# A change to a kernel

A Trainium2 kernel in Tile for eight cores. Each change is traced through the code before it is run; then its result is given, and at the end why.

## The inputs

From the reference program:

~~~python
kernel_name = 'mk_macaron_d1_jaxref_r8_10ee32'
~~~

The reference program's inputs, by name, type and shape, before any split over the cores:

~~~text
L0_attn_x: bfloat16 [8, 512, 128]
L0_attn_Wq: bfloat16 [128, 1024]
L0_attn_Wk: bfloat16 [128, 1024]
L0_attn_Wv: bfloat16 [128, 1024]
L0_attn_Wo: bfloat16 [1024, 128]
L0_attn_bo: bfloat16 [128]
L0_ffn_switch_w: bfloat16 [128, 8]
L0_ffn_switch_b: bfloat16 [8]
L0_ffn_w1: bfloat16 [8, 128, 512]
L0_ffn_b1: bfloat16 [8, 512]
L0_ffn_w2: bfloat16 [8, 512, 128]
L0_ffn_b2: bfloat16 [8, 128]
~~~

## The kernel

This version passes the check below.

~~~python
import numpy as np
import ml_dtypes
import concourse.bass as bass
import concourse.tile as tile
from concourse import mybir
from concourse.libnrt import get_dma_mask_from_physical, logical_to_physical_core_id, CoreAddress
BF = mybir.dt.bfloat16
F32 = mybir.dt.float32
ALU = mybir.AluOpType
ACTF = mybir.ActivationFunctionType
AX = mybir.AxisListType
ENG = mybir.EngineType
def input_shard_spec():
    return {"L0_attn_x": (("core_a", "core_b", "hbm"), None, None)}
def _consts():
    bf = ml_dtypes.bfloat16
    f = 1.0 / 10000.0 ** (np.arange(0, 64, 2, dtype=np.float64) / 64)
    ang = np.arange(512)[None, :] * f[:, None]
    C = np.tile(np.cos(ang), (4, 1))
    S = np.tile(np.sin(ang), (4, 1))
    rope = np.stack([C, S], 1).astype(bf)
    return rope
def kernel(tc, ins, outs):
    nc = tc.nc
    out = outs[0]
    rope_np = _consts()
    rope_d = nc.inline_tensor(rope_np, name="c_rope")
    with (
        tc.sbuf_pool(name="const", bufs=1) as cp,
        tc.sbuf_pool(name="work", bufs=1) as wp,
        tc.sbuf_pool(name="dbl", bufs=2) as dp,
        tc.sbuf_pool(name="xep", bufs=6) as xp,
        tc.psum_pool(name="pbig", bufs=2) as pb,
        tc.psum_pool(name="pffn", bufs=2) as pf,
        tc.psum_pool(name="psml", bufs=2) as ps,
    ):
        xin = cp.tile([128, 4, 128], BF, name="xin")
        xv = ins["L0_attn_x"][0].rearrange("(i p) c -> p i c", p=128)
        nc.sync.dma_start(out=xin[:, 0:2], in_=xv[:, 0:2])
        nc.scalar.dma_start(out=xin[:, 2:4], in_=xv[:, 2:4])
        sw = cp.tile([128, 8], BF, name="sw")
        nc.sync.dma_start(out=sw[:], in_=ins["L0_ffn_switch_w"][:, :])
        small = cp.tile([128, 16], BF, name="small")
        nc.vector.memset(small[:], 0.0)
        nc.scalar.dma_start(out=small[0:1, 0:8], in_=ins["L0_ffn_switch_b"][:].rearrange("(o e) -> o e", o=1))
        idt = cp.tile([128, 128], BF, name="idt")
        nc.vector.memset(idt[:], 1.0)
        nc.gpsimd.affine_select(idt[:], idt[:], pattern=[[1, 128]], compare_op=ALU.is_equal, fill=0.0, base=0, channel_multiplier=-1)
        ident = idt[:]
        selt = cp.tile([128, 128], BF, name="selt")
        nc.vector.memset(selt[:], 0.0)
        nc.vector.memset(selt[0:1, :], 1.0)
        row0 = selt[:]
        w8t = cp.tile([128, 8], F32, name="w8t")
        nc.gpsimd.iota(w8t[:], pattern=[[-1, 8]], base=8, channel_multiplier=0, allow_small_or_imprecise_dtypes=True)
        w8 = w8t[:]
        w8pt = cp.tile([128, 1], F32, name="w8pt")
        nc.gpsimd.iota(w8pt[:], pattern=[[0, 1]], base=8, channel_multiplier=-1, allow_small_or_imprecise_dtypes=True)
        w8p = w8pt[:]
        mhalf = cp.tile([128, 2], F32, name="mhalf")
        nc.vector.memset(mhalf[:], -0.5)
        warm = cp.tile([128, 1], F32, name="warm")
        nc.vector.memset(warm[:], 0.0)
        nc.scalar.activation(warm[:], warm[:], ACTF.Gelu_apprx_tanh)
        w1 = cp.tile([128, 8, 512], BF, name="w1")
        w1v = ins["L0_ffn_w1"].rearrange("e c f -> c e f")
        for q in range(4):
            nc.sync.dma_start(out=w1[:, 2 * q:2 * q + 2, :], in_=w1v[:, 2 * q:2 * q + 2, :])
        b1 = cp.tile([128, 512], BF, name="b1")
        b2 = cp.tile([128, 128], BF, name="b2")
        nc.vector.memset(b1[:], 0.0)
        nc.vector.memset(b2[:], 0.0)
        nc.scalar.dma_start(out=b1[0:8, :], in_=ins["L0_ffn_b1"][:, :])
        nc.scalar.dma_start(out=b2[0:8, :], in_=ins["L0_ffn_b2"][:, :])
        w2 = cp.tile([128, 8, 4, 128], BF, name="w2")
        w2v = ins["L0_ffn_w2"].rearrange("e (p k) d -> p e k d", k=4)
        for q in range(2):
            nc.sync.dma_start(out=w2[:, 4 * q:4 * q + 4], in_=w2v[:, 4 * q:4 * q + 4])
        wqk = cp.tile([128, 2, 1024], BF, name="wqk")
        nc.sync.dma_start(out=wqk[:, 0, :], in_=ins["L0_attn_Wq"][:, :])
        nc.sync.dma_start(out=wqk[:, 1, :], in_=ins["L0_attn_Wk"][:, :])
        rope = cp.tile([128, 2, 512], BF, name="rope")
        nc.sync.dma_start(out=rope[:], in_=rope_d[:, :, :])
        wv = cp.tile([128, 1024], BF, name="wv")
        nc.sync.dma_start(out=wv[:], in_=ins["L0_attn_Wv"][:, :])
        wo = cp.tile([128, 8, 128], BF, name="wo")
        nc.sync.dma_start(out=wo[:], in_=ins["L0_attn_Wo"].rearrange("(k p) d -> p k d", p=128))
        bo = cp.tile([128, 128], BF, name="bo")
        nc.sync.dma_start(out=bo[:], in_=ins["L0_attn_bo"][:].rearrange("(o d) -> o d", o=1).broadcast_to([128, 128]))
        b2h = cp.tile([128, 128], BF, name="b2h")
        nc.gpsimd.tensor_scalar(b2h[:], b2[:], 0.5, None, op0=ALU.mult)
        recv = cp.tile([128, 8, 4, 128], BF, name="recv")
        vx = [cp.tile([128, 16, 65], BF, name=f"vx{i}") for i in range(4)]
        for i in range(4):
            nc.gpsimd.memset(vx[i][:, :, 64:65], 1.0)
        nc.gpsimd.memset(recv[:], 0.0)
        I32 = mybir.dt.int32
        def run(g):
            for _ in g:
                pass
        def layernorm(x, key, tag="s"):
            st = wp.tile([128, 2, 6], F32, name=f"st{key}")
            mv = wp.tile([128, 2, 2], F32, name=f"mv{key}")
            rs = wp.tile([128, 2], F32, name=f"rs{key}")
            xn = wp.tile([128, 2, 128], BF, name=f"xn{key}")
            for i in range(2):
                nc.vector.bn_stats(st[:, i, :], x[i])
                nc.vector.bn_aggr(mv[:, i, :], st[:, i, :])
            vv = wp.tile([128, 2], F32, name=f"vv{key}")
            nc.vector.tensor_scalar(vv[:], mv[:, :, 1], 1e-5, None, op0=ALU.add)
            nc.gpsimd.tensor_tensor(rs[:], vv[:], mhalf[:], op=ALU.pow)
            for i in range(2):
                nc.vector.tensor_scalar(xn[:, i, :], x[i], mv[:, i, 0:1], rs[:, i:i + 1], op0=ALU.subtract, op1=ALU.mult)
            tp = ps.tile([128, 2, 128], BF, name=f"tp{key}", tag=tag)
            for i in range(2):
                nc.tensor.transpose(tp[:, i, :], xn[:, i, :], ident)
            xnT = wp.tile([128, 2, 128], BF, name=f"xnT{key}")
            nc.vector.tensor_copy(xnT[:], tp[:])
            return xnT
        def ffn(x, xo, key, solo, st=None):
            st = {} if st is None else st
            xnT = layernorm(x, key)
            xnTf = xnT[:].rearrange("p i t -> p (i t)")
            yield
            lg = ps.tile([128, 2, 8], F32, name=f"lg{key}", tag="s")
            for i in range(2):
                nc.tensor.matmul(lg[:, i, :], lhsT=xnT[:, i, :], rhs=sw[:], start=True, stop=False)
                nc.tensor.matmul(lg[:, i, :], lhsT=row0, rhs=small[:, 0:8], start=False, stop=True)
            mx = wp.tile([128, 2], F32, name=f"mx{key}")
            nc.vector.tensor_reduce(mx[:], lg[:], axis=AX.X, op=ALU.max)
            v = wp.tile([128, 2, 8], F32, name=f"v{key}")
            for i in range(2):
                nc.vector.scalar_tensor_tensor(v[:, i, :], lg[:, i, :], mx[:, i:i + 1], w8, op0=ALU.is_equal, op1=ALU.mult)
            vm = wp.tile([128, 2], BF, name=f"vm{key}")
            nc.vector.tensor_reduce(vm[:], v[:], axis=AX.X, op=ALU.max)
            eb = ps.tile([128, 2, 128], F32, name=f"eb{key}", tag="s")
            for i in range(2):
                nc.tensor.matmul(eb[:, i, :], lhsT=vm[:, i:i + 1].broadcast_to([128, 128]), rhs=ident, start=True, stop=True)
            ebs = wp.tile([128, 256], BF, name=f"ebs{key}")
            nc.vector.tensor_copy(ebs[:], eb[:].rearrange("p i t -> p (i t)"))
            mT = wp.tile([128, 256], BF, name=f"mT{key}")
            nmx = wp.tile([128, 2], F32, name=f"nmx{key}")
            nc.vector.tensor_scalar(nmx[:], mx[:], -0.5, None, op0=ALU.mult)
            th = wp.tile([128, 2, 8], F32, name=f"th{key}")
            for i in range(2):
                nc.scalar.activation(th[:, i, :], lg[:, i, :], ACTF.Tanh, bias=nmx[:, i:i + 1], scale=0.5)
            td = wp.tile([128, 2, 8], F32, name=f"td{key}")
            nc.vector.tensor_scalar(td[:], th[:], -1.0, 1.0, op0=ALU.mult, op1=ALU.add)
            nc.vector.reciprocal(td[:], td[:])
            nc.vector.scalar_tensor_tensor(td[:], th[:], 1.0, td[:], op0=ALU.add, op1=ALU.mult)
            sm = wp.tile([128, 2], F32, name=f"sm{key}")
            nc.vector.tensor_reduce(sm[:], td[:], axis=AX.X, op=ALU.add)
            yield
            if solo:
                hb = pb.tile([128, 4, 256], F32, name=f"h{key}", tag="b")
                hh = [hb[:, 2 * u:2 * u + 2] for u in range(2)]
            else:
                hh = [pf.tile([128, 2, 256], F32, name=f"h{key}{u}", tag="f")[:] for u in range(2)]
            for ep in range(4):
                for u in range(2):
                    e = 2 * ep + u
                    xe = xp.tile([128, 256], BF, name=f"xe{key}{e}", tag="xe")
                    nc.vector.scalar_tensor_tensor(xe[:], ebs[:], float(8 - e), xnTf, op0=ALU.is_equal, op1=ALU.mult)
                    for k in range(4):
                        nc.tensor.matmul(hh[k // 2][:, k % 2, :], lhsT=w1[:, e, k::4], rhs=xe[:], start=(e == 0 and k % 2 == 0), stop=False, skip_group_check=True)
                yield
            nc.vector.tensor_scalar(mT[:], ebs[:], w8p, None, op0=ALU.is_equal)
            mTf = mT[:]
            for k in range(4):
                nc.tensor.matmul(hh[k // 2][:, k % 2, :], lhsT=b1[:, k::4], rhs=mTf, start=False, stop=True, skip_group_check=True)
            if not st:
                st["hs"] = wp.tile([128, 4, 256], BF, name=f"hs{key}")
                st["gm"] = wp.tile([128, 2, 8], F32, name=f"gm{key}")
                st["acc"] = wp.tile([128, 2, 128], F32, name=f"acc{key}")
            hs, gm, acc = st["hs"], st["gm"], st["acc"]
            for u in range(2):
                nc.scalar.activation(hs[:, 2 * u:2 * u + 2, :], hh[u], ACTF.Gelu_apprx_tanh)
            gt = wp.tile([128, 2], F32, name=f"gt{key}")
            nc.vector.reciprocal(gt[:], sm[:])
            gh = wp.tile([128, 2], F32, name=f"gh{key}")
            nc.vector.tensor_scalar(gh[:], gt[:], 0.5, None, op0=ALU.mult)
            vmf = wp.tile([128, 2], F32, name=f"vmf{key}")
            nc.vector.tensor_copy(vmf[:], vm[:])
            for i in range(2):
                nc.vector.tensor_scalar(gm[:, i, :], v[:, i, :], vmf[:, i:i + 1], gh[:, i:i + 1], op0=ALU.is_equal, op1=ALU.mult)
            bsel = ps.tile([128, 2, 128], F32, name=f"bs{key}", tag="s")
            for i in range(2):
                nc.tensor.matmul(bsel[:, i, :], lhsT=mT[:, 128 * i:128 * i + 128], rhs=b2h[:], start=True, stop=True)
            for i in range(2):
                nc.vector.scalar_tensor_tensor(acc[:, i, :], bsel[:, i, :], gt[:, i:i + 1], x[i], op0=ALU.mult, op1=ALU.add)
            yield
            for i in range(2):
                for half in range(2):
                    if solo and (key == "f0" or i == 1):
                        y = pb.tile([128, 2, 4, 128], F32, name=f"y{key}{i}{half}", tag="b")[:, 0]
                    else:
                        y = pf.tile([128, 4, 128], F32, name=f"y{key}{i}{half}", tag="f")[:]
                    for k in range(4):
                        nc.tensor.matmul(y, lhsT=hs[:, k, 128 * i:128 * i + 128],
                                         rhs=w2[:, 4 * half:4 * half + 4, k, :], start=(k == 0), stop=(k == 3))
                    for e in range(4 * half, 4 * half + 4):
                        dst = xo[i] if e == 7 else acc[:, i, :]
                        nc.vector.scalar_tensor_tensor(dst, y[:, e % 4, :], gm[:, i, e:e + 1], acc[:, i, :], op0=ALU.mult, op1=ALU.add)
                    yield
        rks = {}
        xbs = [cp.tile([128, 2, 128], F32, name=f"xb{h}") for h in range(2)]
        rct = cp.tile([128, 4, 16], F32, name="rct")
        def attn(x, xo, hf):
            aT = layernorm(x, f"a{hf}", "s")
            aTf = aT[:].rearrange("p i t -> p (i t)")
            xb = xbs[hf]
            for i in range(2):
                nc.gpsimd.tensor_tensor(xb[:, i, :], x[i], bo[:], op=ALU.add)
            at = [wp.tile([128, 1024], BF, name=f"at{hf}{i}") for i in range(2)]
            def proj(g):
                pq = pb.tile([128, 2, 2, 256], F32, name=f"pq{hf}{g}", tag="b")
                for z in range(2):
                    for par in range(2):
                        nc.tensor.matmul(pq[:, z, par, :], lhsT=wqk[:, z, 256 * g + par:256 * g + 256:2], rhs=aTf, start=True, stop=True)
                qs = dp.tile([128, 4, 256], BF, name=f"qs{hf}{g}", tag="qs")
                nc.scalar.copy(qs[:], pq[:].rearrange("p z a t -> p (z a) t"))
                t1 = dp.tile([128, 2, 2, 256], BF, name=f"t1{hf}{g}", tag="t1")
                t2 = dp.tile([128, 2, 2, 256], BF, name=f"t2{hf}{g}", tag="t2")
                Cb = rope[:, 0:1, 256 * hf:256 * hf + 256].broadcast_to([128, 4, 256])
                Sb = rope[:, 1:2, 256 * hf:256 * hf + 256].broadcast_to([128, 4, 256])
                nc.vector.tensor_tensor(t1[:].rearrange("p z a t -> p (z a) t"), qs[:], Cb, op=ALU.mult)
                nc.vector.tensor_tensor(t2[:].rearrange("p z a t -> p (z a) t"), qs[:], Sb, op=ALU.mult)
                r = wp.tile([128, 2, 2, 256], BF, name=f"r{hf}{g}")
                nc.vector.tensor_tensor(r[:, :, 0, :], t1[:, :, 0, :], t2[:, :, 1, :], op=ALU.subtract)
                (nc.gpsimd if g >= 2 else nc.vector).tensor_tensor(r[:, :, 1, :], t2[:, :, 0, :], t1[:, :, 1, :], op=ALU.add)
                rks[hf, g] = r
            def vproj(i):
                pv = pb.tile([128, 16, 64], F32, name=f"pv{hf}{i}", tag="b")
                for half in range(2):
                    nc.tensor.matmul(pv[:, 8 * half:8 * half + 8, :], lhsT=aT[:, i, :], rhs=wv[:, 512 * half:512 * half + 512], start=True, stop=True)
                nc.scalar.copy(vx[2 * hf + i][:, :, 0:64], pv[:])
            def scores(g):
                rq = rks[hf, g]
                loc = {}
                if hf == 0:
                    banks = [[(0, 0, 256), (1, 256, 128)]]
                else:
                    banks = [[(0, 0, 256), (1, 256, 256)], [(2, 0, 256), (3, 256, 128)]]
                for bi, bank in enumerate(banks):
                    w = sum(b[2] for b in bank)
                    scs = [pb.tile([128, 2, 512], F32, name=f"sc{hf}{g}{pr}{bi}", tag="b") for pr in range(2)]
                    for (j, off, n) in bank:
                        rk = rks[j // 2, g]
                        for par in range(2):
                            for hh in range(4):
                                hp = 32 * hh
                                nc.tensor.matmul(scs[hh // 2][:, hh % 2, off:off + n], lhsT=rk[hp:hp + 32, 1, par, 128 * (j % 2):128 * (j % 2) + 128],
                                                 rhs=rq[hp:hp + 32, 0, par, 256 - n:256], start=(par == 0), stop=(par == 1),
                                                 tile_position=(hp, 0))
                    for pr in range(2):
                        pt = dp.tile([128, 2, w], BF, name=f"pt{hf}{g}{pr}{bi}", tag=f"pt{pr}{bi}")
                        nc.scalar.activation(pt[:], scs[pr][:, :, 0:w], ACTF.Exp, scale=0.125)
                        for (j, off, n) in bank:
                            if j // 2 == hf:
                                nc.gpsimd.affine_select(pt[:, :, off:off + 128], pt[:, :, off:off + 128], pattern=[[0, 2], [1, 128]], compare_op=ALU.is_ge, fill=0.0, base=0, channel_multiplier=-1)
                            loc[pr, j] = (pt, off + n)
                return loc
            def pvout(g, loc):
                for i in range(2):
                    it = 2 * hf + i
                    o = ps.tile([128, 4, 65], F32, name=f"o{hf}{g}{i}", tag="s")
                    for hh in range(4):
                        for j in range(it + 1):
                            pt, e = loc[hh // 2, j]
                            c0 = e - 256 + 128 * i
                            nc.tensor.matmul(o[:, hh, :], lhsT=pt[:, hh % 2, c0:c0 + 128], rhs=vx[j][:, 4 * g + hh, :],
                                             start=(j == 0), stop=(j == it))
                    rc = rct[:, it, 4 * g:4 * g + 4]
                    nc.vector.reciprocal(rc, o[:, :, 64])
                    nc.vector.tensor_tensor(at[i][:, 256 * g:256 * g + 256].rearrange("p (h d) -> p h d", h=4), o[:, :, 0:64],
                                            rc.rearrange("p (h o) -> p h o", o=1).broadcast_to([128, 4, 64]), op=ALU.mult)
            yield
            proj(0)
            proj(1)
            yield
            prev = None
            for g in range(4):
                loc = scores(g)
                yield
                if g == 0:
                    vproj(0)
                    vproj(1)
                    yield
                if g + 2 < 4:
                    proj(g + 2)
                    yield
                if prev is not None:
                    pvout(g - 1, prev)
                    yield
                prev = loc
            pvout(3, prev)
            yield
            fin = [wout(at[i][:], xb[:, i, :], xo[i], f"{hf}{i}") for i in range(2)]
            for f in fin:
                next(f)
            yield
            for f in fin:
                run(f)
            if hf == 1:
                guard()
            yield
        def wout(a, xbi, dst, key):
            aTs = dp.tile([128, 8, 128], BF, name=f"aTs{key}", tag="aTs")
            tp = ps.tile([128, 8, 128], BF, name=f"otp{key}", tag="s")
            for k in range(8):
                nc.tensor.transpose(tp[:, k, :], a[:, 128 * k:128 * k + 128], ident)
            nc.scalar.copy(aTs[:], tp[:])
            yield
            op = ps.tile([128, 128], F32, name=f"op{key}", tag="s")
            for k in range(8):
                nc.tensor.matmul(op[:], lhsT=aTs[:, k, :], rhs=wo[:, k, :], start=(k == 0), stop=(k == 7))
            nc.vector.tensor_tensor(dst, op[:], xbi, op=ALU.add)
        flag = cp.tile([1, 1], I32, name="flag")
        def guard():
            rv = rct[:].rearrange("p a b -> p (a b)")
            cl = wp.tile([128, 64], F32, name="g_cl")
            nc.vector.tensor_scalar(cl[:], rv, 1e-25, 1e25, op0=ALU.max, op1=ALU.min)
            nc.vector.tensor_tensor(cl[:], cl[:], rv, op=ALU.is_equal)
            rd = wp.tile([128, 1], F32, name="g_rd")
            nc.vector.tensor_reduce(rd[:], cl[:], axis=AX.X, op=ALU.add)
            rb = wp.tile([128, 1], BF, name="g_rb")
            nc.vector.tensor_copy(rb[:], rd[:])
            fp = ps.tile([1, 1], F32, name="g_fp", tag="s")
            nc.tensor.matmul(fp[:], lhsT=rb[:], rhs=vx[0][:, 0, 64:65], start=True, stop=True)
            nc.vector.tensor_copy(flag[:], fp[:])
        def slow_attn():
            ral = wp.tile([128, 2, 4, 2, 512], BF, name="ral")
            val = wp.tile([128, 4, 16, 65], BF, name="val")
            atl = wp.tile([128, 4, 1024], BF, name="atl")
            mng = wp.tile([128, 4, 512], BF, name="mng")
            for i in range(4):
                nc.gpsimd.tensor_copy(val[:, i], vx[i][:])
            for h in range(2):
                for g in range(4):
                    nc.vector.tensor_copy(ral[:, :, g, :, 256 * h:256 * h + 256], rks[h, g][:])
            nc.gpsimd.memset(mng[:], 0.0)
            nc.gpsimd.affine_select(mng[:], mng[:], pattern=[[128, 4], [-1, 512]], compare_op=ALU.is_ge, fill=-1e30, base=0, channel_multiplier=1)
            with tc.For_i(0, 4, 1) as g:
                kst = wp.tile([128, 2, 512], BF, name="kst")
                nc.vector.tensor_copy(kst[:], ral[:, 1, bass.ds(g, 1)].rearrange("p o a t -> p (o a) t"))
                vst = wp.tile([128, 4, 4, 65], BF, name="vst")
                nc.vector.tensor_copy(vst[:], val[:, :, bass.ds(g * 4, 4), :])
                with tc.For_i(0, 4, 1) as i:
                    qst = wp.tile([128, 2, 128], BF, name="qst")
                    nc.vector.tensor_copy(qst[:], ral[:, 0, bass.ds(g, 1), :, bass.ds(i * 128, 128)].rearrange("p o a t -> p (o a) t"))
                    atst = wp.tile([128, 4, 64], BF, name="atst")
                    for hd in range(4):
                        hp = 32 * hd
                        sc = ps.tile([128, 512], F32, name=f"sl_sc{hd}", tag="s")
                        for par in range(2):
                            nc.tensor.matmul(sc[:], lhsT=qst[hp:hp + 32, par, :], rhs=kst[hp:hp + 32, par, :], start=(par == 0), stop=(par == 1), tile_position=(hp, 0))
                        ms = wp.tile([128, 512], F32, name=f"sl_ms{hd}", tag="sl_ms")
                        nc.vector.tensor_tensor(ms[:], sc[:], mng[:, bass.ds(i, 1), :].rearrange("p o t -> p (o t)"), op=ALU.add)
                        nm = wp.tile([128, 1], F32, name=f"sl_nm{hd}", tag="sl_nm")
                        nc.vector.tensor_reduce(nm[:], ms[:], axis=AX.X, op=ALU.max)
                        nc.vector.tensor_scalar(nm[:], nm[:], -0.125, None, op0=ALU.mult)
                        pp = wp.tile([128, 512], BF, name=f"sl_pp{hd}", tag="sl_pp")
                        dn = wp.tile([128, 1], F32, name=f"sl_dn{hd}", tag="sl_dn")
                        nc.scalar.activation(pp[:], ms[:], ACTF.Exp, bias=nm[:], scale=0.125, accum_out=dn[:])
                        nc.vector.reciprocal(dn[:], dn[:])
                        tp = ps.tile([128, 4, 128], BF, name=f"sl_tp{hd}", tag="s")
                        for j in range(4):
                            nc.tensor.transpose(tp[:, j, :], pp[:, 128 * j:128 * j + 128], ident)
                        pT = wp.tile([128, 4, 128], BF, name=f"sl_pT{hd}", tag="sl_pT")
                        nc.vector.tensor_copy(pT[:], tp[:])
                        o = ps.tile([128, 64], F32, name=f"sl_o{hd}", tag="s")
                        for j in range(4):
                            nc.tensor.matmul(o[:], lhsT=pT[:, j, :], rhs=vst[:, j, hd, 0:64], start=(j == 0), stop=(j == 3))
                        nc.vector.tensor_scalar(atst[:, hd, :], o[:], dn[:], None, op0=ALU.mult)
                    nc.vector.tensor_copy(atl[:, bass.ds(i, 1), bass.ds(g * 256, 256)].rearrange("p o d -> p (o d)"), atst[:].rearrange("p h d -> p (h d)"))
            x2l = wp.tile([128, 4, 128], F32, name="x2l")
            xbl = wp.tile([128, 4, 128], F32, name="xbl")
            for h in range(2):
                nc.gpsimd.tensor_copy(xbl[:, 2 * h:2 * h + 2], xbs[h][:])
            with tc.For_i(0, 4, 1) as i:
                sat = wp.tile([128, 1024], BF, name="sl_at")
                nc.vector.tensor_copy(sat[:], atl[:, bass.ds(i, 1)].rearrange("p o d -> p (o d)"))
                sxb = wp.tile([128, 128], F32, name="sl_xb")
                nc.vector.tensor_copy(sxb[:], xbl[:, bass.ds(i, 1)].rearrange("p o d -> p (o d)"))
                sx = wp.tile([128, 128], F32, name="sl_x2")
                run(wout(sat[:], sxb[:], sx[:], "sl"))
                nc.vector.tensor_copy(x2l[:, bass.ds(i, 1)].rearrange("p o d -> p (o d)"), sx[:])
            return x2l
        def slow():
            x2l = slow_attn()
            yl = wp.tile([128, 4, 128], BF, name="sl_yl")
            st = {}
            with tc.For_i(0, 2, 1) as h:
                sx = wp.tile([128, 2, 128], F32, name="sl_sx")
                nc.vector.tensor_copy(sx[:], x2l[:, bass.ds(h * 2, 2)])
                sy = wp.tile([128, 2, 128], BF, name="sl_sy")
                g = ffn([sx[:, i, :] for i in range(2)], [sy[:, i, :] for i in range(2)], "sl", True, st)
                steps(g, 7)
                keep = {k: wp.tile(list(t.shape), t.dtype, name="sl_k" + k) for k, t in st.items()}
                for k, t in st.items():
                    nc.vector.tensor_copy(keep[k][:], t[:])
                run(g)
                nc.vector.tensor_copy(yl[:, bass.ds(h * 2, 2)], sy[:])
            for k, t in keep.items():
                nc.vector.tensor_copy(g1s[k][:], t[:])
            nc.vector.tensor_copy(parts[0][:], yl[:, 0:2])
        x0 = [xin[:, i, :] for i in range(4)]
        x1 = [cp.tile([128, 128], F32, name=f"x1{i}")[:] for i in range(4)]
        x2 = [cp.tile([128, 128], F32, name=f"x2{i}")[:] for i in range(4)]
        parts = [cp.tile([128, n, 128], BF, name=f"mine{h}") for h, n in enumerate((2, 1, 1))]
        mine = [parts[0][:, 0, :], parts[0][:, 1, :], parts[1][:, 0, :], parts[2][:, 0, :]]
        hot = cp.tile([128, 256], BF, name="hot")
        nc.vector.memset(hot[:], 0.0)
        def heat(n):
            sink = pf.tile([128, 256], F32, name=f"sink{n}", tag="f")
            for _ in range(n):
                nc.tensor.matmul(sink[:], lhsT=hot[:, 0:128], rhs=hot[:], start=True, stop=True)
        def weave(gens, order):
            for c in order:
                next(gens[c], None)
        def steps(g, n):
            for _ in range(n):
                next(g)
        def merge(ga, na, gb, nb):
            gens, n, done, live = [ga, gb], [na, nb], [0, 0], [True, True]
            while any(live):
                c = [d / m if l else 1e9 for d, m, l in zip(done, n, live)]
                w = 0 if c[0] <= c[1] else 1
                try:
                    next(gens[w])
                    done[w] += 1
                except StopIteration:
                    live[w] = False
        with tc.collective(replica_groups=[list(range(8))], shared_outs=[recv[:]], sems=3) as cc:
            g1s = {}
            g1 = ffn(x2[2:4], mine[2:4], "g1", True, g1s)
            weave({
                "E": ffn(x0[0:2], x1[0:2], "f0", True),
                "F": ffn(x0[2:4], x1[2:4], "f1", False),
                "A": attn(x1[0:2], x2[0:2], 0),
                "B": attn(x1[2:4], x2[2:4], 1),
                "H": g1,
                "G": ffn(x2[0:2], mine[0:2], "g0", False),
            }, "EEFFEEEEEEEEEAFFFFFAAFAFAFAFAAAABAAABBABABBGBGBGBGBGBGBGBBBHHHGHGHGHGH")
            def send(n):
                lo, hi = ((0, 2), (2, 3), (3, 4))[n]
                for arm in tc.SwitchCoreId([ENG.Pool], n=128):
                    lg = arm.logical
                    rank = lg % 8
                    base = lg - rank
                    dst_phys = logical_to_physical_core_id(base, 0)
                    dst = CoreAddress.from_physical(dst_phys)
                    mask = get_dma_mask_from_physical(int(arm) % 128, dst_phys)
                    if rank != 0:
                        cc.remote_dma(recv[:, rank, lo:hi], parts[n][:], remote_sem=cc.sems[n], pid=dst.pnc, routing_id=dst.rid, dma_engine_mask=mask)
                    else:
                        cc.wait_entry_barrier(synchronizes=[recv[:]])
                        tot = 0
                        for r in range(1, 8):
                            sp = logical_to_physical_core_id(base + r, 0)
                            tot += bin(get_dma_mask_from_physical(sp, dst_phys)).count("1")
                        cc.wait_inc(cc.sems[n], tot, acquire=[recv[:, :, lo:hi]])
                nc.sync.dma_start(out=out[0].rearrange("(i p) c -> p i c", p=128)[:, lo:hi], in_=parts[n][:])
                for i in range(lo, hi):
                    nc.sync.dma_start(out=out[1:8, 128 * i:128 * i + 128, :].rearrange("r p c -> p r c"), in_=recv[:, 1:8, i, :])
            good = nc.values_load(flag[0:1, 0:1], min_val=0, max_val=8192, skip_runtime_bounds_check_because="a count of 8192 flags")
            with tc.If(good < 8192, preferred_fallthrough_block=True):
                slow()
            send(0)
            steps(g1, 2)
            send(1)
            run(g1)
            send(2)
~~~

## The check

Each version is built for the chip and then run in the instruction-level simulator with its race detector on. The run must end, and the outputs must be finite and agree with the reference within bounds. A version can fail by a data race, a semaphore race, a deadlock, NaN or inf, wrong values, a read of memory that it has not written, or a refusal by the build. The simulator fills memory that was never written with NaN and refuses most reads of bytes that still belong to an earlier tile. Tile gives a tile its slot at its first write; tiles of one tag take their slots in the order in which the code first writes them, while other ready work may be reordered; a deadlock over slots is found when the kernel is built.

## Change 1, to the kernel above

~~~diff
--- before.py
+++ after.py
@@ -88,12 +88,10 @@
         bo = cp.tile([128, 128], BF, name="bo")
         nc.sync.dma_start(out=bo[:], in_=ins["L0_attn_bo"][:].rearrange("(o d) -> o d", o=1).broadcast_to([128, 128]))
         b2h = cp.tile([128, 128], BF, name="b2h")
-        nc.gpsimd.tensor_scalar(b2h[:], b2[:], 0.5, None, op0=ALU.mult)
         recv = cp.tile([128, 8, 4, 128], BF, name="recv")
+        nc.gpsimd.memset(recv[:, 0:4], 0.0)
+        nc.vector.memset(recv[:, 4:8], 0.0)
         vx = [cp.tile([128, 16, 65], BF, name=f"vx{i}") for i in range(4)]
-        for i in range(4):
-            nc.gpsimd.memset(vx[i][:, :, 64:65], 1.0)
-        nc.gpsimd.memset(recv[:], 0.0)
         I32 = mybir.dt.int32
         def run(g):
             for _ in g:
@@ -415,6 +413,11 @@
             sink = pf.tile([128, 256], F32, name=f"sink{n}", tag="f")
             for _ in range(n):
                 nc.tensor.matmul(sink[:], lhsT=hot[:, 0:128], rhs=hot[:], start=True, stop=True)
+        def fills():
+            yield
+            nc.gpsimd.tensor_scalar(b2h[:], b2[:], 0.5, None, op0=ALU.mult)
+            for i in range(4):
+                nc.gpsimd.memset(vx[i][:, :, 64:65], 1.0)
         def weave(gens, order):
             for c in order:
                 next(gens[c], None)
@@ -440,8 +443,9 @@
                 "A": attn(x1[0:2], x2[0:2], 0),
                 "B": attn(x1[2:4], x2[2:4], 1),
                 "H": g1,
+                "M": fills(),
                 "G": ffn(x2[0:2], mine[0:2], "g0", False),
-            }, "EEFFEEEEEEEEEAFFFFFAAFAFAFAFAAAABAAABBABABBGBGBGBGBGBGBGBBBHHHGHGHGHGH")
+            }, "EEFFMMEEEEEEEEEAFFFFFAAFAFAFAFAAAABAAABBABABBGBGBGBGBGBGBGBBBHHHGHGHGHGH")
             def send(n):
                 lo, hi = ((0, 2), (2, 3), (3, 4))[n]
                 for arm in tc.SwitchCoreId([ENG.Pool], n=128):
~~~

### Trace

1. Hunks in order.
(a) Set-up: the Pool `tensor_scalar` that fills `b2h` is removed. `nc.gpsimd.memset(recv[:], 0.0)` is replaced by a Pool memset of `recv[:, 0:4]` and a Vector memset of `recv[:, 4:8]`, both placed before the `vx` list. The loop of four Pool memsets on `vx[i][:, :, 64:65]` is removed.
(b) A new generator `fills()` has one bare `yield`, then the `b2h` instruction and the four `vx` memsets.
(c) The weave dictionary gains `"M": fills()`, and the order string gains `MM` after `EEFF`.
No PSUM tile, pool, tag or shape changes, and no explicit semaphore is touched.

2. Does the `recv` split cover every byte? `recv` is `[128, 8, 4, 128]` BF, so one partition holds 8 * 4 * 128 = 4096 elements, or 8192 bytes. `recv[:, 0:4]` is elements 0 to 2047 and `recv[:, 4:8]` is elements 2048 to 4095. The halves meet at byte 4096 with no gap and no overlap. The reads `recv[:, 1:8, i, :]` with i from 0 to 3 touch ranks 1 to 7: ranks 1 to 3 come from the Pool half, ranks 4 to 7 from the Vector half. Cores other than rank 0 also run those output DMAs and receive nothing, so the zeros are what they read. Every byte has a writer.

3. Are the two memsets legal and free of conflict? Both write SBUF in bf16 with a constant. The Vector start is 4096 bytes into the row, aligned for bf16. The two run on different engines and may overlap in time, but their bytes are disjoint. Any contention on the port shared by Vector and GpSimd costs time only; the Trainium skill's SBUF page describes an exclusive lock, not corruption. Neither instruction has a tensor input, so the Vector hang over inputs from two quadrants does not arise.

4. Can a peer's remote write land before the Vector half is zeroed? That is the sharp question of this hunk: formerly all of `recv` was cleared on Pool, the engine that runs the `SwitchCoreId([ENG.Pool], n=128)` arms. Now ranks 4 to 7 are cleared on another engine. For rank r the remote write is `cc.remote_dma(recv[:, rank, lo:hi], parts[n][:], ...)` into core 0. The collective is opened with `shared_outs=[recv[:]]`, naming the whole tile, after both memsets in the trace. The entry barrier names it as well: `cc.wait_entry_barrier(synchronizes=[recv[:]])`. A dependency taken from accesses to `recv` therefore includes the Vector write, and semaphores are generated from those accesses, not from an engine's identity. How the ready signal is lowered is not printed. In time, the Vector memset needs no input and stands in set-up, while the first send follows the whole weave and the load of `flag`. The printed declarations order it.

5. The local output DMA: is it ordered after the Vector half on cores that take the `rank != 0` arm? `nc.sync.dma_start(..., in_=recv[:, 1:8, i, :])` reads bytes written by Pool and by Vector, an ordinary read after write in the tile's access history. On core 0 `cc.wait_inc(cc.sems[n], tot, acquire=[recv[:, :, lo:hi]])` adds the remote writers; `tot` still counts ranks 1 to 7 and is unaffected by who did the zeroing.

6. Does `fills()` really emit its body? By hand through `weave`, which calls `next(gens[c], None)`: the first `M` enters the function and stops at the bare `yield`, emitting nothing. The second `M` resumes, emits the `b2h` instruction, emits i = 0, 1, 2, 3, and returns; the StopIteration is swallowed by the default `None`. With a single `M` nothing would have been written, so the count matters, and the string `EEFFMMEEEEEEEEEA...` has exactly two. With the `MM` taken out the string equals the old one, so no other generator gains or loses a step. `M` is a dictionary key, and `b2h` and `vx` are names of the enclosing function, bound before the call.

7. Is `b2h` written before its first reader? In `ffn` the steps are: 1 ends after the layer norm, 2 after `sm`, 3 to 6 end the four `ep` trips, and 7 emits `bsel` with `rhs=b2h[:]`. At `MM`, E and F have each done two steps, so they stand at the head of `hb`/`hh`. E reaches step 7 on the fifth E after `MM`; F reaches it after the first A. G, H and the `ffn` inside `slow()` come later. The write precedes all of these in the trace, so the Pool to TensorE edge points the right way. Its own source `b2` is filled by a Vector memset and then by the scalar-queue DMA into rows 0 to 7, both emitted in set-up.

8. Is the ones column of `vx` written before its readers? The readers are `pvout`, with `rhs=vx[j][:, 4 * g + hh, :]` over 65 columns, `guard`, with `rhs=vx[0][:, 0, 64:65]`, and `slow_attn`, which copies `vx[i][:]` whole. The first step of A comes nine E after `MM`, and `pvout(0, ...)` comes many A steps further on. All four tiles are done in one `M` step, so `vx[2]` and `vx[3]` for B are covered too. Every reader finds column 64 filled.

9. Can `vproj` collide with the moved memset? `nc.scalar.copy(vx[2 * hf + i][:, :, 0:64], pv[:])` writes columns 0 to 63 of each 65-wide row; the memset writes column 64. Rows are 130 bytes apart, so the bytes are disjoint, and the copy is emitted after the memset anyway. Neither order loses data.

10. Could the moved Pool work close a cycle? Pool's neighbours before `M` are the two `pow` instructions of E's and F's layer norms; after it come the `pow` instructions of the later layer norms, the `xb` adds, `affine_select` and the Pool share of the rope add. The `b2h` instruction waits only on the `b2` DMA and memset, which depend on no compute of the weave. The `vx` memsets wait on nothing. These instructions write untagged single tiles in `cp` (`bufs=1`, each under its own name), so no slot must be released for them, and a later first write of `b2h` or `vx` takes room already in that pool. PSUM tags `b`, `f` and `s` keep their order of first writes. No wait leads back to Pool.

11. Do values change? `b2h` is still 0.5 * `b2`, column 64 still 1.0, `recv` still 0.0. Nothing in the set-up between the old and new places read them.

12. Weighing: the riskiest new access is the Vector memset of `recv[:, 4:8]` against the remote DMAs of ranks 4 to 7. It is closed by `shared_outs=[recv[:]]` together with `wait_entry_barrier(synchronizes=[recv[:]])`, which name the whole tile whichever engine wrote it. The next, the two-step generator, is closed by the double `M`. The forecast is a pass; a data race on `recv` is the remaining possibility.

Verdict before the run: it passes the check (chance of passing: 91 in 100).

### Result

The version passed the check.

## Why change 1 passed

A near version failed with a data race:

~~~text
concourse.bass_interp.WorkerRaceCondition: Worker process crashed during simulation: 1 (exit code 1)
Worker 1 raised bass_rust.RaceCondition: Multi-core race on recv_164: prior op issued by core 0, current op issued by core 6 (detected on core 0)
WRITE(recv_164) without proper synchronization with prior op WRITE(recv_164) which is core 0 Pool instruction #16, but this WRITE is only synchronized with core 0 Pool instructions through #4.
Prior Instruction I-288 :  PL Memset wait:S[DMAHOSTGEN0_88]>=16 out=[dt.bfloat16@recv_164_set:[[4096, 128], [1, 4096]]] mode=Const constant=0  update:S[Pool_88]++1 layer=timed_kernel
[cut]
~~~

From that version to this one:

~~~diff
--- before.py
+++ after.py
@@ -90,4 +90,6 @@
         b2h = cp.tile([128, 128], BF, name="b2h")
         recv = cp.tile([128, 8, 4, 128], BF, name="recv")
+        nc.gpsimd.memset(recv[:, 0:4], 0.0)
+        nc.vector.memset(recv[:, 4:8], 0.0)
         vx = [cp.tile([128, 16, 65], BF, name=f"vx{i}") for i in range(4)]
         I32 = mybir.dt.int32
@@ -417,5 +419,4 @@
             for i in range(4):
                 nc.gpsimd.memset(vx[i][:, :, 64:65], 1.0)
-            nc.gpsimd.memset(recv[:], 0.0)
         def weave(gens, order):
             for c in order:
~~~

The weak place is the clearing of `recv` on core 0 against the remote writes of its peers. Core 0's own semaphores do not by themselves hold a peer back; the peer needs a ready signal from core 0 that comes after the clearing.

Here both memsets stand in set-up, before `with tc.collective(..., shared_outs=[recv[:]], sems=3) as cc:` is traced. The near version put one `nc.gpsimd.memset(recv[:], 0.0)` at the end of `fills()`, which the weave runs inside that block. It kept the same `shared_outs` and `cc.wait_entry_barrier(synchronizes=[recv[:]])`, and still raced. The message names core 0 Pool instruction #16, a Memset over all 4096 elements of `recv`, and a write issued by core 6 that is ordered only after Pool instructions through #4.

So the rule, read from the message and the two versions, is that the ready signal covers accesses to the shared buffer traced before the collective opens, and not a later one. How the signal is lowered is not printed; the two versions show only which memsets it covers.

Rank 6 covers elements 3072 to 3583, in the half that Vector now clears. The pass shows that the signal covers Vector's write as well as Pool's. The moved `b2h` and `vx` fills are local and are traced before their readers.

On a chip. No chip run of this version is shown, and a pass in the simulator leaves that open.

The trace in hindsight. Step 4 decided it, by noting that the collective opens "after both memsets in the trace"; that position is the real protection.

Step 12 is false where it says the access is "closed by `shared_outs=[recv[:]]` together with `wait_entry_barrier(synchronizes=[recv[:]])`". The near version has both lines and raced, so they are not enough; what differs here is the memsets' place before the collective opens. Step 4's last sentence, "The printed declarations order it", is false in the same way. Step 4's appeal to time, "the first send follows the whole weave", orders nothing between cores: the near version's memset also preceded every send in the trace.

Step 4 left the lowering of the signal open. The result settles that a Vector write is covered too. The recounted figures hold: 4096 elements, two `M`, the fifth E, nine E between `MM` and the first A.

To carry over. When the initial fill of a buffer listed in `shared_outs=` is moved or split, check that every part of it is still traced before the `tc.collective` block opens; naming the buffer there or in the entry barrier did not cover a fill traced inside the block.
